# A change to a kernel

A Trainium2 kernel in raw Bass. Each change is traced through the code before it is run; then its result is given, and at the end why.

## The inputs

From the reference program:

~~~python
kernel_name = 'mk_decoder_preln_d4_seqx_r8_54ed21'
~~~

The reference program's inputs, by name, type and shape:

~~~text
x: float32 [4, 256, 256]
ctx_2048: float32 [4, 256, 256]
L0_attn_Wq: float32 [256, 512]
L0_attn_Wk: float32 [256, 256]
L0_attn_Wv: float32 [256, 256]
L0_attn_Wo: float32 [512, 256]
L0_ffn_up_kernel: float32 [256, 1024]
L0_ffn_up_bias: float32 [1024]
L0_ffn_down_kernel: float32 [1024, 256]
L0_ffn_down_bias: float32 [256]
L1_attn_ln1_g: float32 [256]
L1_attn_ln1_b: float32 [256]
L1_attn_ln2_g: float32 [256]
L1_attn_ln2_b: float32 [256]
L1_attn_tm_w: float32 [256]
L1_attn_tm_u: float32 [256]
L1_attn_tm_mu_r: float32 [256]
L1_attn_tm_mu_k: float32 [256]
L1_attn_tm_mu_v: float32 [256]
L1_attn_tm_Wr: float32 [256, 256]
L1_attn_tm_Wk: float32 [256, 256]
L1_attn_tm_Wv: float32 [256, 256]
L1_attn_tm_Wout: float32 [256, 256]
L1_attn_cm_mu_r: float32 [256]
L1_attn_cm_mu_k: float32 [256]
L1_attn_cm_Wr: float32 [256, 256]
L1_attn_cm_Wk: float32 [256, 256]
L1_attn_cm_Wv: float32 [256, 256]
L1_xattn_gamma: float32 []
L1_ffn_down_w: float32 [256, 128]
L1_ffn_down_b: float32 [128]
L1_ffn_up_w: float32 [128, 256]
L1_ffn_up_b: float32 [256]
L1_ffn_router_w: float32 [256, 8]
L1_ffn_router_b: float32 [8]
L1_ffn_shared_w1: float32 [128, 128]
L1_ffn_shared_b1: float32 [128]
L1_ffn_shared_w2: float32 [128, 128]
L1_ffn_shared_b2: float32 [128]
L1_ffn_core_w: float32 [256, 256]
L1_ffn_core_b: float32 [256]
L1_ffn_e0_w1: float32 [128, 128]
L1_ffn_e0_b1: float32 [128]
L1_ffn_e0_w2: float32 [128, 128]
L1_ffn_e0_b2: float32 [128]
L1_ffn_e1_w1: float32 [128, 256]
L1_ffn_e1_b1: float32 [256]
L1_ffn_e1_w2: float32 [256, 128]
L1_ffn_e1_b2: float32 [128]
L1_ffn_e2_w1: float32 [128, 384]
L1_ffn_e2_b1: float32 [384]
L1_ffn_e2_w2: float32 [384, 128]
L1_ffn_e2_b2: float32 [128]
L1_ffn_e3_w1: float32 [128, 512]
L1_ffn_e3_b1: float32 [512]
L1_ffn_e3_w2: float32 [512, 128]
L1_ffn_e3_b2: float32 [128]
L1_ffn_e4_w1: float32 [128, 128]
L1_ffn_e4_b1: float32 [128]
L1_ffn_e4_w2: float32 [128, 128]
L1_ffn_e4_b2: float32 [128]
L1_ffn_e5_w1: float32 [128, 256]
L1_ffn_e5_b1: float32 [256]
L1_ffn_e5_w2: float32 [256, 128]
L1_ffn_e5_b2: float32 [128]
L1_ffn_e6_w1: float32 [128, 384]
L1_ffn_e6_b1: float32 [384]
L1_ffn_e6_w2: float32 [384, 128]
L1_ffn_e6_b2: float32 [128]
L1_ffn_e7_w1: float32 [128, 512]
L1_ffn_e7_b1: float32 [512]
L1_ffn_e7_w2: float32 [512, 128]
L1_ffn_e7_b2: float32 [128]
L2_attn_wq: float32 [256, 256]
L2_attn_wk: float32 [256, 64]
L2_attn_wv: float32 [256, 64]
L2_attn_wo: float32 [256, 256]
L2_ffn_router_w: float32 [16, 256]
L2_ffn_w_gate: float32 [16, 256, 176]
L2_ffn_w_up: float32 [16, 256, 176]
L2_ffn_w_down: float32 [16, 176, 256]
L2_ffn_sh_gate: float32 [256, 704]
L2_ffn_sh_up: float32 [256, 704]
L2_ffn_sh_down: float32 [704, 256]
L2_ffn_sh_gate_w: float32 [256, 1]
L3_attn_wq: float32 [256, 256]
L3_attn_wk: float32 [256, 64]
L3_attn_wv: float32 [256, 64]
L3_attn_wo: float32 [256, 256]
L3_xattn_w: float32 [256]
L3_xattn_u: float32 [256]
L3_ffn_W_up: float32 [1024, 256]
L3_ffn_W_gate: float32 [1024, 256]
L3_ffn_W_down: float32 [256, 1024]
~~~

## The kernel

This version passes the check below. Parts that the changes do not touch are left out, as marked.

~~~python
from contextlib import ExitStack
import numpy as np
import concourse.bass as bass
from concourse import mybir
F32 = mybir.dt.float32
BF16 = mybir.dt.bfloat16
U32 = mybir.dt.uint32
ALU = mybir.AluOpType
ACT = mybir.ActivationFunctionType
AX = mybir.AxisListType.X
P = 128
B, T, D = 4, 256, 256
TT = B * T // P
KD = D // P
CH = 512
NCH = B * T // CH
TPC = CH // P
# ... lines 18 to 52 left out
A_AT, A_N = columns(A_SIZES)
B_AT, B_N = columns(B_SIZES)
L_AT, L_N = columns(L_SIZES)
# ... lines 56 to 84 left out
        first = d % 2 == 0 if paired else d < hd // 2
# ... lines 86 to 110 left out
def build_decoder(nc, x, ctx, wa, wb, wl, w2s, w2u, w2d, vec, rowv, const, out):
    es = ExitStack()
    def sb(name, shape, dt=F32):
        return es.enter_context(nc.sbuf_tensor(name, shape, dt))
    def sem(name):
        return es.enter_context(nc.semaphore(name))
    X = sb("X", [P, TT, D])
    H = sb("H", [P, TT, D])
# ... lines 119 to 121 left out
    WA = sb("WA", [P, A_N])
# ... lines 123 to 129 left out
    WB = wb_store.enter_context(nc.sbuf_tensor("WB", [P, B_N], F32))
    PS = es.enter_context(nc.psum_tensor("PS", [P, 8, 512], F32))
# ... lines 132 to 139 left out
    wB = lambda name, k=None: part(WB, B_AT, name, k)
    wL = lambda name, k=None: part(WA, L_AT, name, k)
# ... lines 142 to 165 left out
    S = {n: sem(n) for n in names}
    done = dict.fromkeys(names, 0)
# ... lines 168 to 175 left out
    for name, (before, ended) in OVER.items():
        S[name] = S[before]
        done[name] = ended
# ... lines 179 to 182 left out
    def loads(sp):
# ... lines 184 to 186 left out
        last = A_AT["wr"][0]
        first = A_AT["o0"][0]
# ... lines 189 to 206 left out
    def warm(pe, bank, n):
        for _ in range(n):
            pe.matmul(PS[:, bank, :].rearrange("p (a n) -> p a n", a=4), identb[:],
                      identb[:].rearrange("p (a n) -> p a n", a=1).to_broadcast([P, 4, P]), start=True, stop=True)
    def norm_steps(st, src, dst, dstT=None, first=False, rows=None, pre=None, copies=None, parts=None, tbank=None, begun=True):
# ... lines 212 to 220 left out
        tbank = tbank or (lambda g: g)
        two = lambda g: slice(2 * g, 2 * g + 2)
        turned = lambda g: PS[:, tbank(g), :].rearrange("p (k n) -> p k n", k=KD)
        left = lambda g: dstT(slice(0, KD), g)
        split = lambda j, g: parts[:, j, :, g * 256:(g + 1) * 256]
        def begin():
# ... lines 227 to 234 left out
        def columns(eng, g):
# ... lines 236 to 239 left out
        def tokens(eng, g):
            eng.wait_ge(S["normed"], d["normed"] + 2 * g + 2)
        def measure(dve, g):
# ... lines 243 to 253 left out
        def apply(dve, g):
# ... lines 255 to 260 left out
        def rest_of(dve, g):
            dve.wait_ge(S["part_first"], d["part_first"] + g + 1)
            dve.tensor_tensor(left(g), turned(g), split(0, g), ALU.subtract).then_inc(S["part_rest"], 1)
        def third(dve, g):
# ... lines 265 to 276 left out
        def vector_rest(dve):
# ... lines 278 to 304 left out
        def root(act, g):
# ... lines 306 to 309 left out
        def copy(act, g):
# ... lines 311 to 313 left out
            else:
                act.activation(split(0, g), turned(g), ACT.Copy).then_inc(S["part_first"], 1)
        def second(act, g):
            act.wait_ge(S["part_rest"], d["part_rest"] + g + 1)
            act.activation(split(1, g), left(g), ACT.Copy).then_inc(S["part_second"], 1)
# ... lines 319 to 328 left out
        def product(pe, g):
            lhs, rhs, nk = rows
            for t in (2 * g, 2 * g + 1):
                for k in range(nk):
                    last = pe.matmul(PS[:, 4 + g, t % 2 * D:(t % 2 + 1) * D], lhs(k, t), rhs(k), start=k == 0, stop=k == nk - 1)
                last.then_inc(S["o_proj"], 1)
        def turn(pe, g):
            if first and g == 0:
                pe.wait_ge(S["ident_in"], 16)
            tokens(pe, g)
            for k in range(KD):
                for j in range(2):
                    last = pe.transpose(PS[:, tbank(g), k * 256 + j * P:k * 256 + (j + 1) * P],
                                        dst[:, 2 * g + j, k * P:(k + 1) * P], ident)
            last.then_inc(S["turned"], 1)
# ... lines 344 to 350 stand in the diff
            ps = PS[:, 4 + g, :].rearrange("p (t n) -> p t n", t=2)
            if gate is None:
                link(dve, dve.tensor_tensor(v, ps, v, ALU.add), "dve_chain")
# ... lines 354 to 359 left out
    BEGUN = 2
    def to_HT(k, g):
        return HT[:, k, g * 256:(g + 1) * 256]
    def capped_attention(QT, KT, V, wo, scale, softcap, after):
# ... lines 364 to 368 left out
        with ExitStack() as st:
            def tmp(name, shape, dt=F32):
                return st.enter_context(nc.sbuf_tensor(name + tag, shape, dt))
# ... lines 372 to 380 left out
            with nc.Block() as block:
                @block.tensor
                def _(pe):
                    def score(p):
# ... lines 385 to 387 left out
                        for n in range(2):
                            for h in range(2):
# ... lines 390 to 392 left out
                                last = pe.matmul(scores(p)[:, h, n * T:n * T + T - n * P], k, q, start=True, stop=True,
                                                 skip_group_check=True, tile_position=(at, 0))
                        last.then_inc(S["cap_scores"], 1)
                    def product(g):
# ... lines 397 to 404 left out
                        for what in range(2):
                            for n in range(2):
                                for s in range(4):
                                    at = 32 * s
                                    src = PT[:, (2 * g + s // 2) % 6, s % 2, n * T:n * T + T - n * P]
                                    if what == 0:
                                        lhs = V[:, 2 * b + n, (u // 2) * P + at:(u // 2) * P + at + 32]
                                        last = pe.matmul(values(g)[at:at + 32, n * P:T], lhs, src, start=n == 0, stop=n == 1,
                                                         skip_group_check=True, tile_position=(0, at))
                                    else:
                                        last = pe.matmul(sums(b)[at:at + 32, n * P:T], ones8[:, u, :], src,
                                                         start=u == 0 and n == 0, stop=u == UNITS - 1 and n == 1,
                                                         skip_group_check=True, tile_position=(0, at))
# ... lines 418 to 504 left out
    def shifted_attention(hd, causal, scale, queries, keys, values, output, gamma=None, norm=None, ready=None, prepare=None,
# ... lines 506 to 514 left out
        with ExitStack() as st:
            def tmp(name, shape, dt=F32):
                return st.enter_context(nc.sbuf_tensor(name + tag, shape, dt))
# ... lines 518 to 520 left out
            if r == 1:
                M4, R4, S4 = (tmp(x, [P, 2, 2, 4]) for x in ("MA", "MB", "MC"))
                MR = tmp("MR", [P, 2, T], BF16)
# ... lines 524 to 533 left out
            turned = PS[:, 2, 0:P].bitcast(BF16)
# ... lines 535 to 1037 left out
    def project_paired(w, hd, V, spread, arrived=None, begun=None, **norm_of):
# ... lines 1039 to 1136 left out
    def grouped_attention(layer, w, hd, scale, arrived=None, turned=False, copies=None, **norm_of):
        QT = HT
        st = ExitStack()
# ... lines 1140 to 1158 left out
    def self_attention(layer, w, nq, hd, scale, softcap, arrived, beside):
        st = ExitStack()
        QT = st.enter_context(nc.sbuf_tensor(f"QT{layer}", [P, nq, B * T], F32))
        KT = st.enter_context(nc.sbuf_tensor(f"KT{layer}", [P, 2, B * T], F32))
        V = st.enter_context(nc.sbuf_tensor(f"V{layer}", [P, TT, D], F32))
        project(w, nq, hd, QT, KT, V, beside, arrived, first=masks)
        norm = norm_steps(st, X, H)
# ... lines 1166 to 1238 left out
        turn = {m + 2: m for m in range(early)}
# ... lines 1240 to 1284 left out
        return dict(begin=begin, tensor=beside_tensor, vector=beside_vector, scalar=beside_scalar, turn=turned_over, copy=copied)
# ... lines 1286 to 1299 left out
                    def go_up(i, c):
                        if i == 0:
                            norm["columns"](pe, 2 * c + 1)
                        if i >= 1:
                            pe.wait_ge(S["act_out"], d["act_out"] + NCH * (i - 1) + c + 1)
                        for k in range(KD):
                            for j in range(3):
                                last = pe.matmul(PS[:, 2 * c + 1, :], up(i, k), parts[:, j, k, c * CH:(c + 1) * CH],
                                                 start=k == 0 and j == 0, stop=k == KD - 1 and j == 2)
                        last.then_inc(S["up_ps"], 1)
# ... lines 1310 to 1315 left out
                    def last_down(c):
                        for j, name in enumerate(("pr_first", "pr_second", "pr_third")):
                            pe.wait_ge(S[name], d[name] + NCH * (n - 1) + c + 1)
                            for q in range(TPC):
                                last = down_step(n - 1, c, q, j)
                        last.then_inc(S["down_ps"], 1)
                    def down_step(i, c, q, j):
                        t = c * TPC + q
                        return pe.matmul(PS[:, 4 + t // 2, (t % 2) * D:(t % 2 + 1) * D], AP_[:, j, c, q * P:(q + 1) * P],
                                         down(i), start=False, stop=i == n - 1 and j == 2, skip_group_check=True)
# ... lines 1326 to 1351 left out
                        dve.tensor_tensor(AP_[:, 2, m % NCH], a, AP_[:, 1, m % NCH], ALU.subtract).then_inc(S["pr_third"], 1)
# ... lines 1353 to 1389 left out
    def mixing():
# ... lines 1391 to 1393 left out
        with ExitStack() as st:
# ... lines 1395 to 1401 left out
            EK = tmp("EK", [P, KD, B * T])
# ... lines 1403 to 1414 left out
            with nc.Block() as block:
# ... lines 1416 to 1531 left out
                def _(pe):
# ... lines 1533 to 1539 left out
                    def product(g, n, w, bank):
# ... lines 1541 to 1639 left out
                def _(act):
                    def root(which, g, at):
# ... lines 1642 to 1673 left out
                    def gates(g):
# ... lines 1675 to 1686 left out
                    for g in range(B + 3):
                        if g < B:
                            keep(g)
                        if 1 <= g <= B:
                            root(1, g - 1, 2)
                        if 3 <= g <= B + 2:
                            pad_second(g - 3)
                        if g == 5:
                            squares(0)
                            gates(0)
                    for g in range(1, B):
                        squares(g)
                        gates(g)
                    for g in range(B):
# ... lines 1701 to 1707 stand in the diff
        owner = [e for e in range(E1) for _ in range(FB1[e])]
        work = [(f, c) for f in (NF, *range(NF)) for c in range(NCH)]
        NWK = len(work)
        CORE = (2, 3, 6, 7)
        with ExitStack() as st:
            def tmp(name, shape, dt=F32):
                return st.enter_context(nc.sbuf_tensor(name + tag, shape, dt))
            G, LG, PRB, RK = (tmp(x, [P, TT, E]) for x in ("G", "LG", "PRB", "RK"))
            r1, r2 = (tmp(x, [P, TT]) for x in ("ra", "rb"))
            GT, GH, MT = (tmp(x, [P, B * T]) for x in ("GT", "GH", "MT"))
            C1, C2 = (MT[:, j * TT * E * E:(j + 1) * TT * E * E].rearrange("p (t e f) -> p t e f", t=TT, e=E) for j in range(2))
            GB = tmp("GB", [P, E, B * T])
            cc = tmp("cc", [P, 4])
            bsum = tmp("bsum", [P, D])
# ... lines 1722 to 1727 stand in the diff
            with nc.Block() as block:
                @block.sync
                def _(sp):
                    sp.wait_ge(S["gates_copied"], d["gates_copied"] + 1)
                    sp.dma_start(gate_rows[0:E, :], GT[0:E, :]).then_inc(S["gates_sent"], 16)
                    sp.wait_ge(S["gates_sent"], d["gates_sent"] + 16)
# ... lines 1734 to 1737 left out
                def _(pe):
                    def go_up(n):
                        f, c = work[n]
                        if n < 2:
                            pe.wait_ge(S["narrow_gelu"], c + 1)
                        else:
                            pe.wait_ge(S["act_out"], d["act_out"] + n - 1)
                        w = wB("w1")[:, f * P:(f + 1) * P] if f < NF else wB("sh1")
                        pe.matmul(PS[:, n % 2, :], w, GH[:, c * CH:(c + 1) * CH], start=True, stop=True).then_inc(S["up_ps"], 1)
                    def go_down(n):
                        f, c = work[n]
                        pe.wait_ge(S["mult_out"], d["mult_out"] + n + 1)
                        w = wB("w2")[:, f * P:(f + 1) * P] if f < NF else wB("sh2")
                        pe.matmul(PS[:, 4 + c, :], w, HB[:, n % 4, :], start=n < NCH, stop=n >= NWK - NCH
                                  ).then_inc(S["down_ps"], 1)
# ... lines 1753 to 1775 left out
                    route(1).then_inc(S["route_logits"], 1)
# ... lines 1777 to 1779 left out
                    warm(pe, 5, 8)
                    pe.wait_ge(S["gates"], d["gates"] + 1)
                    for t in range(TT):
                        last = pe.transpose(PS[0:E, 4 + t // 4, (t % 4) * P:(t % 4 + 1) * P], G[:, t, :], ident)
                    last.then_inc(S["turned"], 1)
# ... lines 1785 to 1787 left out
                    for n in range(NWK):
                        if n + 2 < NWK:
                            go_up(n + 2)
# ... lines 1791 to 1802 stand in the diff
                        act.wait_ge(S["narrow"], c + 1)
                        act.activation(GH[:, c * CH:(c + 1) * CH], PS[:, 2 + c, :], ACT.Gelu, bias=vv("b_down1")
                                       ).then_inc(S["narrow_gelu"], 1)
                    narrow_gelu(0)
                    norm["copy"](act, 2)
                    norm["copy"](act, 3)
                    act.wait_ge(S["dve_mark"], d["dve_mark"] + 1)
                    act.activation(PRB[:], PRB[:], ACT.Exp).then_inc(S["act_mark"], 1)
                    act.wait_ge(S["dve_mark"], d["dve_mark"] + 2)
                    act.activation(LG[:], LG[:], ACT.Exp).then_inc(S["act_mark"], 1)
                    narrow_gelu(1)
                    act.activation(GX, HT[:], ACT.Gelu).then_inc(S["core_gelu"], 1)
                    for n, (f, c) in enumerate(work):
                        act.wait_ge(S["up_ps"], d["up_ps"] + n + 1)
                        if n >= 4:
# ... lines 1818 to 1823 stand in the diff
                    norm["tokens"](pool, TT // 2 - 1)
                    pool.wait_ge(S["row_sum"], 1)
                    pool.wait_ge(S["gates"], d["gates"] + 1)
                    row = bsum[:].rearrange("p (a n) -> p a n", a=1).to_broadcast([P, TT, D])
                    pool.tensor_tensor(X[:], X[:], row, ALU.add).then_inc(S["row_added"], 1)
                @block.vector
                def _(dve):
                    L = lambda ins: link(dve, ins, "dve_chain")
                    def add(g):
                        dve.wait_ge(S["o_proj"], d["o_proj"] + g + 1)
                        v = X[:, 2 * g:2 * g + 2, :]
                        ps = PS[:, CORE[g], :].rearrange("p (t n) -> p t n", t=2)
                        dve.tensor_tensor(v, ps, v, ALU.add).then_inc(S["x_added"], 1)
# ... lines 1837 to 1839 left out
                    dve.wait_ge(S["route_logits"], d["route_logits"] + 1)
# ... lines 1841 to 1843 left out
                    dve.tensor_tensor(PRB[:], LG[:], wide(r1), ALU.subtract).then_inc(S["dve_mark"], 1)
                    dve.wait_ge(S["act_mark"], d["act_mark"] + 1)
# ... lines 1846 to 1849 left out
                    dve.tensor_tensor(LG[:], PRB[:], wide(r2), ALU.subtract).then_inc(S["dve_mark"], 1)
# ... lines 1851 to 1859 left out
                    dve.wait_ge(S["act_mark"], d["act_mark"] + 2)
# ... lines 1861 to 1863 left out
                    dve.tensor_tensor(G[:], LG[:], wide(r2), ALU.mult).then_inc(S["gates"], 1)
                    dve.wait_ge(S["turned"], d["turned"] + 1)
                    dve.tensor_copy(GT[0:E, :].rearrange("p (a n) -> p a n", a=2), PS[0:E, 4:6, :]).then_inc(S["gates_copied"], 1)
# ... lines 1867 to 1871 left out
                    for n, (f, c) in enumerate(work):
# ... lines 1873 to 1876 left out
                        dve.wait_ge(S["act_out"], d["act_out"] + n + 1)
                        if n >= 4:
                            dve.wait_ge(S["down_ps"], d["down_ps"] + n - 3)
                        if f < NF:
                            ins = dve.scalar_tensor_tensor(HB[:, n % 4, :], HA[:, n % 4, :], gelu_b1[:, f:f + 1],
                                                           GB[:, owner[f], c * CH:(c + 1) * CH], ALU.subtract, ALU.mult)
# ... lines 1883 to 1898 stand in the diff
        PAIRS = TT * TOP2
        reused = {"placed": "cap_tanh", "weighed": "cap_exp", "built": "cap_masked", "located": "cap_pv", "coded": "cap_scores",
                  "hidden_turned": "cap_copied", "hidden_copied": "cap_wide"}
        for name, before in reused.items():
            S[name] = S[before]
            done[name] = done[before]
        with ExitStack() as st:
            def tmp(name, shape, dt=F32):
                return st.enter_context(nc.sbuf_tensor(name + tag, shape, dt))
# ... lines 1908 to 1912 left out
            AO, MO = (tmp(x, [P, NCH, CH]) for x in ("AO", "MO"))
# ... lines 1914 to 1956 left out
            with nc.Block() as block:
# ... lines 1958 to 1985 left out
                def _(pe):
                    def go_up(i, c, halves=(0, 1)):
                        if 0 in halves:
                            if c == 0:
                                pe.wait_ge(S[f"w_slot{i % RING2}"], 16 * (i // RING2 + 1))
                            if i == FRONT:
                                pe.wait_ge(S["mult_out"], d["mult_out"] + routed(NBLK - 1))
                            elif i >= 1:
                                pe.wait_ge(S["mult_out"], d["mult_out"] + units(i - 1, c))
                        last_half = 0 if i == NSH - 1 else 1
                        for half in halves:
                            if half > last_half:
                                continue
                            for k in range(KD):
                                last = pe.matmul(PS[:, 2 * c + half, :], chunk(i, half)[:, k * P:(k + 1) * P],
                                                 HT[:, k, c * CH:(c + 1) * CH], start=k == 0, stop=k == KD - 1)
                            if half == last_half:
                                last.then_inc(S["up_ps"], 1)
                    def go_down(i, c):
# ... lines 2005 to 2007 left out
                        for j in range(TPC):
                            t = c * TPC + j
                            last = pe.matmul(PS[:, 4 + t // 2, (t % 2) * D:(t % 2 + 1) * D], MO[:, c, j * P:(j + 1) * P],
                                             chunk(i, 2), start=i in (0, FRONT) and t % 2 == 0, stop=i in (FRONT - 1, NSH - 1),
                                             skip_group_check=True)
# ... lines 2013 to 2019 left out
                    def count(pe):
# ... lines 2021 to 2024 left out
                        for t in range(1, TT):
                            pe.matmul(PS[:, 7, t * E2:n], ones[:], m[:, 0:(TT - t) * E2], start=False, stop=t == TT - 1,
                                      skip_group_check=True)
                        for t in range(TT):
                            last = pe.matmul(PS[:, 7, n:n + E2], ones[:], m[:, t * E2:(t + 1) * E2], start=False, stop=t == TT - 1,
                                             skip_group_check=True)
# ... lines 2031 to 2129 left out
                def _(act):
# ... lines 2131 to 2138 left out
                    def turned(b):
# ... lines 2140 to 2186 left out
                def _(dve):
# ... lines 2188 to 2195 left out
                        dve.tensor_tensor(MO[0:n, c], ps, AO[0:n, c], ALU.mult).then_inc(S["mult_out"], 1)
# ... lines 2197 to 2202 left out
                        dve.tensor_tensor(HID[:, b % 2, 0:I2], up_bank(b)[:, I2:2 * I2], AE[:, b % 2], ALU.mult).then_inc(S["mult_out"], 1)
# ... lines 2204 to 2222 left out
                    dve.tensor_tensor(PRB, LB, wide(r1), ALU.subtract).then_inc(S["dve_mark"], 1)
# ... lines 2224 to 2245 left out
                    dve.tensor_copy(CNT[:], PS[:, 7, 0:(TT + 1) * E2]).then_inc(S["gates_copied"], 1)
# ... lines 2247 to 2322 left out
                    for g in range(BEGUN):
                        if g == 0:
                            dve.wait_ge(S["down_ps"], d["down_ps"] + units(NSH - 1, 0))
# ... lines 2326 to 2329 left out
                def _(pool):
                    def gather(b):
                        j = b % RINGX
                        if b >= RINGX:
                            pool.wait_ge(S["turned"], d["turned"] + b - RINGX + 1)
# ... lines 2335 to 2344 left out
                    for b in range(NBLK):
                        if b + RINGX + AHEAD < NBLK:
                            gather(b + RINGX + AHEAD)
# ... lines 2348 to 2354 stand in the diff
                return st.enter_context(nc.sbuf_tensor(name + tag, shape, dt))
            O, PN, QN = (tmp(x, [P, KD, B, T + 1]) for x in ("O", "PN", "QN"))
            KEEP, EK, EV, AO, EN, NV = (tmp(x, [P, KD, B, T]) for x in ("KEEP", "EK", "EV", "AO", "EN", "NV"))
# ... lines 2358 to 2363 stand in the diff
            old = lambda a, b: a[:, :, b, 0:T]
            pair = lambda bank: PS[:, bank, :].rearrange("p (k t) -> p k t", k=KD)
            dens, nums = (lambda b: pair(b % 2)), (lambda b: pair(2 + b % 2))
            with nc.Block() as block:
                @block.vector
                def _(dve):
                    def gaps(b):
                        norm["columns"](dve, b)
# ... lines 2372 to 2388 left out
                    def olds(b):
                        dve.wait_ge(S["old_exp"], b + 1)
                        dve.wait_ge(S["totals"], 2 * KD * b + KD)
                        dve.tensor_tensor(EK[:, :, b, :], AO[:, :, b, :], old(QN, b), ALU.mult).then_inc(S["old_sums"], 1)
                        if b == 0:
                            dve.wait_ge(S["totals"], 2 * KD * (b + 1))
                            dve.tensor_tensor(KEEP[:, :, b, :], AO[:, :, b, :], old(PN, b), ALU.mult).then_inc(S["old_values"], 1)
# ... lines 2396 to 2411 left out
                    norm["apply"](dve, 2)
                    gaps(1)
                    norm["apply"](dve, 3)
                    for b in range(B):
# ... lines 2416 to 2418 left out
                            gaps(2)
                        else:
                            quotients(b - 1)
# ... lines 2422 to 2427 stand in the diff
                        pool.wait_ge(S["new_exp"], b + 1)
                        if b:
                            pool.wait_ge(S["old_sums"], b + 1)
                            pool.wait_ge(S["totals"], 2 * KD * (b + 1))
                            pool.tensor_tensor(KEEP[:, :, b, :], AO[:, :, b, :], old(PN, b), ALU.mult).then_inc(S["old_values"], 1)
# ... lines 2433 to 2439 left out
                def _(act):
                    def exps(b):
# ... lines 2442 to 2449 left out
                        def exp(n):
                            a, name = ((KEEP, "keep_exp"), (EK, "key_exp"), (AO, "old_exp"), (EN, "new_exp"))[n]
# ... lines 2452 to 2455 left out
                        exp(1)
                        excess(((AO, 1.0, u), (EN, -1.0, nu)))
                        exp(2)
# ... lines 2459 to 2465 stand in the diff
                    exps(0)
                    norm["copy"](act, 2)
                    exps(1)
                    norm["copy"](act, 3)
                    exps(2)
                    copy(0)
# ... lines 2472 to 2477 stand in the diff
                        pe.wait_ge(S["old_sums"], b + 1)
                        pe.wait_ge(S["new_exp"], b + 1)
                        if b >= 2:
# ... lines 2481 to 2491 left out
                    def turn(b):
                        for j in range(2):
                            pe.matmul(PS[:, 4 + b, j * D:(j + 1) * D], ident, X[:, 2 * b + j, :], start=j == 0, stop=False,
                                      skip_group_check=True)
                        pe.wait_ge(S["quotients"], b + 1)
                        for j in range(2):
                            for k in range(KD):
                                last = pe.matmul(PS[:, 4 + b, j * D + k * P:j * D + (k + 1) * P], EV[:, k, b, j * P:(j + 1) * P], ident,
                                                 start=False, stop=True, skip_group_check=True)
                        last.then_inc(S["turned"], 1)
                    norm["tensor"](pe)
                    sums(0)
                    for b in range(1, B):
# ... lines 2505 to 2512 stand in the diff
        at = L_N + RING2 * 3 * D
        exact = [a.bitcast(BF16) for a in (WA[:, at:at + 1024], mats[0][:, 0:1024], mats[0][:, 1024:2048])]
        pieces = [(j, slice(m * CH, (m + 1) * CH)) for j in range(3) for m in range(NPC)]
        rs = sb("rs", [P, 3 * NPC])
        total = sb("total", [P, 4])
        SC = sb("SC", [P, 4])
        th = sb("th", [P, 2, 4])
# ... lines 2520 to 2525 left out
        def over_partitions(pe, at):
            pe.wait_ge(S["abs_sums"], len(pieces))
            pe.matmul(at[:, 0:len(pieces)], cst("ones"), rs[:], start=False, stop=True, skip_group_check=True).then_inc(S["abs_total"], 1)
        def scales(dve, at):
# ... lines 2530 to 2532 left out
            L(dve.tensor_scalar(SC[:, 0:3], total[:, 0:3], 1.0 / (F3 * D), 1e-8, ALU.mult, ALU.add))
            L(dve.tensor_scalar(th[:, 0, 0:3], SC[:, 0:3], 0.5, None, ALU.mult))
            L(dve.tensor_scalar(th[:, 1, 0:3], SC[:, 0:3], -0.5, None, ALU.mult))
        def replace(dve, scratch, n):
            if n < len(pieces):
                j, c = pieces[n]
                w = mats[j][:, c]
# ... lines 2540 to 2546 stand in the diff
        with ExitStack() as st:
            def tmp(name, shape, dt=F32):
# ... lines 2549 to 2555 stand in the diff
                def _(pe):
                    def go_up(i, c):
                        if i == 0:
                            norm["columns"](pe, 2 * c + 1)
                        if i >= 1:
                            pe.wait_ge(S["mult_out"], d["mult_out"] + NCH * (i - 1) + c + 1)
                        for half, w in enumerate((up, gate)):
                            for k in range(KD):
                                for j in range(3):
                                    last = pe.matmul(PS[:, 2 * c + half, :], w[:, k, i * P:(i + 1) * P],
                                                     parts[:, j, k, c * CH:(c + 1) * CH], start=k == 0 and j == 0,
                                                     stop=k == KD - 1 and j == 2)
                        last.then_inc(S["up_ps"], 1)
# ... lines 2569 to 2580 stand in the diff
                        warm(pe, 3, 4)
# ... lines 2582 to 2595 stand in the diff
                            act.wait_ge(S["mult_out"], d["mult_out"] + NCH * (i - 1) + c + 1)
                        act.activation(AO[:, c], PS[:, 2 * c, :], ACT.Silu, scale=SC[:, 0:1]).then_inc(S["act_out"], 1)
                    def first(i, c):
                        act.wait_ge(S["mult_out"], d["mult_out"] + NCH * i + c + 1)
                        if i >= 1:
                            act.wait_ge(S["down_ps"], d["down_ps"] + NCH * (i - 1) + c + 1)
                        act.activation(MP[:, 0, c], MO[:, c], ACT.Copy).then_inc(S["pr_first"], 1)
                    def second(i, c):
# ... lines 2604 to 2610 stand in the diff
                            silu(*work[m + 1])
# ... lines 2612 to 2618 stand in the diff
                        if i >= 1:
                            dve.wait_ge(S["pr_third"], d["pr_third"] + m - NCH)
                        dve.scalar_tensor_tensor(MO[:, c], PS[:, 2 * c + 1, :], SC[:, 1:2], AO[:, c], ALU.mult, ALU.mult
                                                 ).then_inc(S["mult_out"], 1)
                    def rest_of(i, c):
                        dve.wait_ge(S["pr_first"], d["pr_first"] + NCH * i + c + 1)
                        dve.tensor_tensor(MO[:, c], MO[:, c], MP[:, 0, c], ALU.subtract).then_inc(S["pr_rest"], 1)
                    def third(i, c):
                        dve.wait_ge(S["pr_second"], d["pr_second"] + NCH * i + c + 1)
                        dve.tensor_tensor(MP[:, 2, c], MO[:, c], MP[:, 1, c], ALU.subtract).then_inc(S["pr_third"], 1)
# ... lines 2629 to 2635 left out
                    for g in range(TT // 2):
                        if g % 2 == 0:
                            dve.wait_ge(S["down_ps"], d["down_ps"] + NCH * (n - 1) + g // 2 + 1)
                        v = X[:, 2 * g:2 * g + 2, :]
                        ps = PS[:, 4 + g, :].rearrange("p (t n) -> p t n", t=2)
                        dve.scalar_tensor_tensor(v, ps, SC[:, 2:3], v, ALU.mult, ALU.add).then_inc(S["x_added"], 1)
                @block.sync
                def _(sp):
                    for g in range(TT // 2):
                        sp.wait_ge(S["x_added"], d["x_added"] + g + 1)
                        sp.dma_start(tok(out)[:, 2 * g:2 * g + 2, :], X[:, 2 * g:2 * g + 2, :]).then_inc(S["out_done"], 16)
# ... lines 2647 to 2649 left out
    def cross16(copied, following):
# ... lines 2651 to 2653 left out
        def copies(act, g):
            norm["tokens"](act, g)
            masked_heads(act, stores["queries"], H[two(g)], hd, two(g)).then_inc(S["heads_copied"], 1)
# ... lines 2657 to 2665 left out
        left, norm = copied(copies)
# ... lines 2667 to 2674 left out
        left.close()
    def layers():
        left, norm, QT = self_attention(0, {"q": wA("q0", KD), "k": wA("k0", KD),
                                  "v": wA("v0", KD), "o": wA("o0", 4)}, 4, 32, D ** -0.5, softcap=50.0,
                              arrived=(S["a_in"], 16), beside=quantise_fp4())
        split = QT[:].rearrange("p j n -> p (j n)").bitcast(BF16)[:, 0:3 * KD * B * T].rearrange("p (i k n) -> p i k n", i=3, k=KD)
        following = norm_steps(None, X, H, to_HT, tbank=lambda g: (1, 3, 0, 2)[g], parts=split)
        cross_attention(32, norm=norm, following=following)
        mlp(F0 // P, up=lambda i, k: up0[:, k, i * P:(i + 1) * P], down=lambda i: dn0[:, i, :], bias=vv("b_up0"), norm=following)
        left.close()
# ... lines 2685 to 2703 stand in the diff
    k = w.shape[0] // P
    return w.reshape(k, P, -1).transpose(1, 0, 2).reshape(P, -1)
def column_of(v):
    return v.reshape(-1, P).T
# ... lines 2708 to 2716 left out
def layout(i):
# ... lines 2718 to 2732 left out
    gate, up = wide(n["L2_ffn_sh_gate"]), wide(n["L2_ffn_sh_up"])
    down = np.concatenate([n["L2_ffn_sh_down"], np.zeros((pad, D), np.float32)])
    halves = lambda w: w.reshape(KD, P, NSH, P).transpose(2, 1, 0, 3).reshape(NSH, P, KD * P)
    w2s = np.ascontiguousarray(np.concatenate([halves(gate), halves(up), down.reshape(NSH, P, D)], axis=2))
    both = w2s[NSH - 1, :, 0:2 * KD * P].reshape(P, 2, KD, P)
# ... lines 2738 to 2763 left out
~~~

## The check

Each version is built for the chip and then run in the instruction-level simulator with its race detector on. The run must end, and the outputs must be finite and agree with the reference within bounds. A version can fail by a data race, a semaphore race, a deadlock, NaN or inf, wrong values, a read of memory that it has not written, or a refusal by the build. The simulator fills memory that was never written with NaN and refuses most reads of bytes that still belong to an earlier tile.

## Change 1, to the kernel above

~~~diff
--- before.py
+++ after.py
@@ -344,7 +344,7 @@
         def tensor(pe):
             for g in range(G):
                 turn(pe, g)
-        return dict(rest_of=rest_of, parts=parts, vector_rest=vector_rest, scalar_rest=scalar_rest, begin=begin, root=root, copy=copy, measure=measure, apply=apply, vector=vector, scalar=scalar, tensor=tensor, product=product, turn=turn, columns=columns, tokens=tokens)
+        return dict(rest_of=rest_of, third=third, second=second, parts=parts, vector_rest=vector_rest, scalar_rest=scalar_rest, begin=begin, root=root, copy=copy, measure=measure, apply=apply, vector=vector, scalar=scalar, tensor=tensor, product=product, turn=turn, columns=columns, tokens=tokens)
     def add_sums(gate=None):
         def pre(dve, g):
             v = X[:, 2 * g:2 * g + 2, :]
@@ -1701,7 +1701,7 @@
                         root(2, g, 3)
             done["stats"] += 3 * TT
             done["moments"] += 3 * TT
-    def experts1(norm):
+    def experts1(norm, following):
         E = E1
         NF = sum(FB1)
         tag = str(nc.next_id())
@@ -1722,6 +1722,12 @@
             HA, HB = (tmp(x, [P, 4, CH]) for x in ("HA", "HB"))
             GX = H[:].rearrange("p t d -> p (t d)").rearrange("p (k n) -> p k n", k=KD)
             d = dict(done)
+            for name, k in (("gates_sent", 16), ("gates_copied", 1), ("gates", 1), ("turned", 1), ("route_logits", 1), ("act_mark", 2),
+                            ("up_ps", NWK), ("act_out", NWK), ("mult_out", NWK), ("down_ps", NWK), ("dve_mark", 4),
+                            ("o_proj", TT // 2 + TT), ("x_added", TT // 2 + TT)):
+                done[name] += k
+            following["begin"]()
+            last_bank = lambda t: PS[:, (0, 1, 2, 3, 6, 7, 0, 1)[t], 0:D]
             wide = lambda a: a[:].rearrange("p (t e) -> p t e", e=1).to_broadcast([P, TT, E])
             logits = PS[:, 4, 0:TT * E].rearrange("p (t e) -> p t e", e=E)
             router = wB("router", KD)
@@ -1791,12 +1797,19 @@
                         if n == 0:
                             pe.wait_ge(S["gates_copied"], d["gates_copied"] + 1)
                         go_down(n)
-                    pe.wait_ge(S["dve_mark"], d["dve_mark"] + 3)
+                    pe.wait_ge(S["x_added"], d["x_added"] + TT // 2)
                     for t in range(TT):
-                        if t >= 4:
-                            pe.wait_ge(S["x_added"], d["x_added"] + TT // 2 + t - 3)
-                        pe.matmul(PS[:, t % 4, 0:D], MT[:, t * P:(t + 1) * P], wB("up"), start=True, stop=True
+                        if t % TPC == 0:
+                            pe.wait_ge(S["dve_mark"], d["dve_mark"] + 3 + t // TPC)
+                        if t >= 6:
+                            pe.wait_ge(S["x_added"], d["x_added"] + TT // 2 + t - 5)
+                        pe.matmul(last_bank(t), MT[:, t * P:(t + 1) * P], wB("up"), start=True, stop=True
                                   ).then_inc(S["o_proj"], 1)
+                    pe.wait_ge(S["x_added"], d["x_added"] + TT // 2 + 4)
+                    warm(pe, 2, 4)
+                    for g in range(BEGUN):
+                        following["turn"](pe, g)
+                        warm(pe, 2, 4)
                 @block.scalar
                 def _(act):
                     def narrow_gelu(c):
@@ -1818,6 +1831,10 @@
                             act.wait_ge(S["mult_out"], d["mult_out"] + n - 3)
                         b = vv("b1")[:, f:f + 1] if f < NF else vv("b_sh1")
                         act.activation(HA[:, n % 4, :], PS[:, n % 2, :], ACT.Gelu, bias=b).then_inc(S["act_out"], 1)
+                    for g in range(BEGUN):
+                        following["root"](act, g)
+                    for g in range(BEGUN):
+                        following["copy"](act, g)
                 @block.gpsimd
                 def _(pool):
                     pool.tensor_tensor(bsum[:], rv("b_up1"), rv("b_core"), ALU.add).then_inc(S["row_sum"], 1)
@@ -1883,16 +1900,22 @@
                         else:
                             ins = dve.tensor_scalar(HB[:, n % 4, :], HA[:, n % 4, :], 0.1, None, ALU.mult)
                         ins.then_inc(S["mult_out"], 1)
-                    dve.wait_ge(S["down_ps"], d["down_ps"] + NWK)
-                    dve.tensor_scalar(MT[:].rearrange("p (a n) -> p a n", a=2), PS[:, 4:6, :], cc[:, 2:3], None,
-                                      ALU.add).then_inc(S["dve_mark"], 1)
-                    for t in range(TT):
+                    def add_last(t):
                         dve.wait_ge(S["o_proj"], d["o_proj"] + TT // 2 + t + 1)
-                        dve.tensor_tensor(X[:, t, :], X[:, t, :], PS[:, t % 4, 0:D], ALU.add).then_inc(S["x_added"], 1)
-            for name, k in (("gates_sent", 16), ("gates_copied", 1), ("gates", 1), ("turned", 1), ("route_logits", 1), ("act_mark", 2),
-                            ("up_ps", NWK), ("act_out", NWK), ("mult_out", NWK), ("down_ps", NWK), ("dve_mark", 3),
-                            ("o_proj", TT // 2 + TT), ("x_added", TT // 2 + TT)):
-                done[name] += k
+                        dve.tensor_tensor(X[:, t, :], X[:, t, :], last_bank(t), ALU.add).then_inc(S["x_added"], 1)
+                    for c in range(NCH):
+                        dve.wait_ge(S["down_ps"], d["down_ps"] + NWK - NCH + c + 1)
+                        dve.tensor_scalar(MT[:, c * CH:(c + 1) * CH], PS[:, 4 + c, :], cc[:, 2:3], None, ALU.add
+                                          ).then_inc(S["dve_mark"], 1)
+                    for g in range(BEGUN):
+                        add_last(2 * g)
+                        add_last(2 * g + 1)
+                        dve.wait_ge(S["x_added"], d["x_added"] + TT // 2 + 2 * g + 2)
+                        following["measure"](dve, g)
+                    for g in range(BEGUN):
+                        following["apply"](dve, g)
+                    for t in range(2 * BEGUN, TT):
+                        add_last(t)
     def experts2(norm, following, sums, over_partitions, scales, replace):
         tag = str(nc.next_id())
         FRONT = 3
@@ -2348,7 +2371,7 @@
                         pool.wait_ge(S["evacuated"], d["evacuated"] + b + 1)
                         pool.indirect_dma_start(chosen, bass.IndirectOffsetOnAxis(DEST[:, b:b + 1], 0), YB[:, b % RINGE, :], None,
                                                 bounds_check=SPARE_ROW - 1, oob_is_err=False).then_inc(S[f"out_slot{b % RINGE}"], 16)
-    def wkv_scan(left, norm):
+    def wkv_scan(left, norm, following):
         tag = str(nc.next_id())
         with ExitStack() as st:
             def tmp(name, shape, dt=F32):
@@ -2358,6 +2381,9 @@
             nw, nu = (tmp(x, [P, KD]) for x in ("nw", "nu"))
             d = dict(done)
             done["dve_chain"] += 5
+            done["turned"] += B
+            done["x_added"] += B
+            following["begin"]()
             K = HT[:].rearrange("p k (b t) -> p k b t", t=T)
             V = CXT[:].rearrange("p k (b t) -> p k b t", t=T)
             w, u = vv("w3"), vv("u3")
@@ -2422,6 +2448,9 @@
                         if b == 1:
                             gaps(3)
                     quotients(B - 1)
+                    for g in range(BEGUN):
+                        dve.wait_ge(S["x_added"], d["x_added"] + g + 1)
+                        following["measure"](dve, g)
                 @block.gpsimd
                 def _(pool):
                     for b in range(B):
@@ -2459,7 +2488,8 @@
                         exp(3)
                     def copy(b):
                         act.wait_ge(S["turned"], d["turned"] + b + 1)
-                        act.activation(X[:, 2 * b:2 * b + 2, :], PS[:, 4 + b, :].rearrange("p (t n) -> p t n", t=2), ACT.Copy)
+                        act.activation(X[:, 2 * b:2 * b + 2, :], PS[:, 4 + b, :].rearrange("p (t n) -> p t n", t=2), ACT.Copy
+                                       ).then_inc(S["x_added"], 1)
                     norm["copy"](act, 0)
                     norm["root"](act, 3)
                     norm["copy"](act, 1)
@@ -2472,6 +2502,8 @@
                     exps(3)
                     for b in range(1, B):
                         copy(b)
+                    for g in range(BEGUN):
+                        following["root"](act, g)
                 @block.tensor
                 def _(pe):
                     def sums(b):
@@ -2505,8 +2537,6 @@
                         sums(b)
                         turn(b - 1)
                     turn(B - 1)
-            done["turned"] += B
-        left.close()
     def ternary():
         mats = [wL(x) for x in ("up3", "gate3", "dn3")]
         NPC = 2048 // CH
@@ -2540,7 +2570,7 @@
                 link(dve, dve.tensor_scalar(scratch, w, th[:, 1, j:j + 1], None, ALU.is_lt), "dve_chain")
                 link(dve, dve.scalar_tensor_tensor(exact[j][:, c], w, th[:, 0, j:j + 1], scratch, ALU.is_gt, ALU.subtract), "dve_chain")
         return exact, SC, sums, over_partitions, scales, replace
-    def ternary_mlp(exact, SC, parts):
+    def ternary_mlp(exact, SC, norm):
         up, gate = (a.rearrange("p (k n) -> p k n", k=KD) for a in exact[0:2])
         down = exact[2].rearrange("p (i n) -> p i n", n=D)
         n = F3 // P
@@ -2549,7 +2579,7 @@
                 return st.enter_context(nc.sbuf_tensor(name, shape, dt))
             AO, MO = tmp("AO3", [P, NCH, CH]), tmp("MO3", [P, NCH, CH])
             MP = tmp("MP3", [P, 3, NCH, CH], BF16)
-            norm = norm_steps(st, X, H, to_HT, parts=parts, tbank=lambda g: 4 + g)
+            parts = norm["parts"]
             d = dict(done)
             with nc.Block() as block:
                 @block.tensor
@@ -2569,12 +2599,20 @@
                     def go_down(i, c):
                         pe.wait_ge(S["pr_third"], d["pr_third"] + NCH * i + c + 1)
                         for q in range(TPC):
-                            t = c * TPC + q
                             for j in range(3):
-                                last = pe.matmul(PS[:, 4 + t // 2, (t % 2) * D:(t % 2 + 1) * D], MP[:, j, c, q * P:(q + 1) * P],
-                                                 down[:, i, :], start=i == 0 and t % 2 == 0 and j == 0, stop=i == n - 1 and j == 2,
-                                                 skip_group_check=True)
+                                last = down_step(i, c, q, j)
                         last.then_inc(S["down_ps"], 1)
+                    def last_down(c):
+                        for j, name in enumerate(("pr_first", "pr_second", "pr_third")):
+                            pe.wait_ge(S[name], d[name] + NCH * (n - 1) + c + 1)
+                            for q in range(TPC):
+                                last = down_step(n - 1, c, q, j)
+                        last.then_inc(S["down_ps"], 1)
+                    def down_step(i, c, q, j):
+                        t = c * TPC + q
+                        return pe.matmul(PS[:, 4 + t // 2, (t % 2) * D:(t % 2 + 1) * D], MP[:, j, c, q * P:(q + 1) * P],
+                                         down[:, i, :], start=i == 0 and t % 2 == 0 and j == 0, stop=i == n - 1 and j == 2,
+                                         skip_group_check=True)
                     warm(pe, 3, 8)
                     for g in range(TT // 2):
                         norm["turn"](pe, g)
@@ -2582,14 +2620,14 @@
                     warm(pe, 3, 6)
                     for c in range(NCH):
                         go_up(0, c)
-                    for i in range(n):
+                    for i in range(n - 1):
                         for c in range(NCH):
-                            if i + 1 < n:
-                                go_up(i + 1, c)
+                            go_up(i + 1, c)
                             go_down(i, c)
+                    for c in range(NCH):
+                        last_down(c)
                 @block.scalar
                 def _(act):
-                    norm["scalar"](act)
                     def silu(i, c):
                         act.wait_ge(S["up_ps"], d["up_ps"] + NCH * i + c + 1)
                         if i >= 1:
@@ -2604,7 +2642,18 @@
                         act.wait_ge(S["pr_rest"], d["pr_rest"] + NCH * i + c + 1)
                         act.activation(MP[:, 1, c], MO[:, c], ACT.Copy).then_inc(S["pr_second"], 1)
                     work = [(i, c) for i in range(n) for c in range(NCH)]
+                    norm["copy"](act, 0)
+                    norm["copy"](act, 1)
+                    norm["second"](act, 0)
+                    norm["root"](act, 2)
+                    norm["second"](act, 1)
+                    norm["root"](act, 3)
+                    act.activation(AO[:, 0, 0:1], SC[:, 0:1], ACT.Silu)
+                    norm["copy"](act, 2)
+                    norm["copy"](act, 3)
+                    norm["second"](act, 2)
                     silu(*work[0])
+                    norm["second"](act, 3)
                     for m, w in enumerate(work):
                         first(*w)
                         if m + 1 < len(work):
@@ -2612,7 +2661,20 @@
                         second(*w)
                 @block.vector
                 def _(dve):
-                    norm["vector"](dve)
+                    for g in range(BEGUN):
+                        norm["apply"](dve, g)
+                    norm["measure"](dve, 2)
+                    norm["rest_of"](dve, 0)
+                    norm["rest_of"](dve, 1)
+                    norm["third"](dve, 0)
+                    norm["measure"](dve, 3)
+                    norm["third"](dve, 1)
+                    norm["apply"](dve, 2)
+                    norm["apply"](dve, 3)
+                    for g in (2, 3):
+                        norm["rest_of"](dve, g)
+                    for g in (2, 3):
+                        norm["third"](dve, g)
                     def mult(i, c):
                         m = NCH * i + c + 1
                         dve.wait_ge(S["act_out"], d["act_out"] + m)
@@ -2685,19 +2747,22 @@
         mixing()
         following = norm_steps(None, X, H, to_HT, tbank=lambda g: 4 + g)
         cross_attention(32, gamma=rv("gamma"), loads=late_loads, following=following)
-        experts1(following)
+        first = norm_steps(None, X, H, to_HT, tbank=lambda g: 4 + g, begun=False)
+        experts1(following, first)
         wb_store.close()
         exact, SC, *scale_work = ternary()
         following = norm_steps(None, X, H, to_HT, tbank=lambda g: 2 + g, begun=False)
         cross16(lambda copies: grouped_attention(2, {"q": wL("q2", KD), "k": wL("k2", KD),
-                                  "v": wL("v2", KD), "o": wL("o2", KD)}, 8, 8 ** -0.5, arrived=(S["late_in"], 16), copies=copies), following)
+                                  "v": wL("v2", KD), "o": wL("o2", KD)}, 8, 8 ** -0.5, arrived=(S["late_in"], 16), copies=copies, begun=first), following)
         second = norm_steps(None, X, H, to_HT, tbank=lambda g: (0, 1, 6, 7)[g], begun=False, pre=add_sums(SGC))
         experts2(following, second, *scale_work)
         left, norm = grouped_attention(3, {"q": wL("q3", KD), "k": wL("k3", KD),
                                   "v": wL("v3", KD), "o": wL("o3", KD)}, 16, 0.25, turned=True, begun=second)
-        wkv_scan(left, norm)
-        parts = sb("parts", [P, 3, KD, B * T], BF16)
-        ternary_mlp(exact, SC, parts)
+        parts = left.enter_context(nc.sbuf_tensor("parts", [P, 3, KD, B * T], BF16))
+        last = norm_steps(None, X, H, to_HT, parts=parts, tbank=lambda g: 4 + g, begun=False)
+        wkv_scan(left, norm, last)
+        ternary_mlp(exact, SC, last)
+        left.close()
     layers()
     es.close()
 def blocks(w):
~~~

### Trace

1. Hunks, in order.
- `norm_steps` also returns `third` and `second`.
- `experts1` takes `following`; the `done` updates move ahead of the block, `dve_mark` +4; `following["begin"]()`; `last_bank` = banks 0,1,2,3,6,7,0,1.
- PE tail: new waits on `x_added` and `dve_mark`, `warm(pe, 2, 4)`, `turn` 0 and 1 into banks 4, 5.
- ACT tail: `root`, `copy` for g = 0, 1.
- DVE tail: `MT` filled per chunk from bank 4+c; `add_last`, `measure`, `apply`.
- `wkv_scan` takes `following`; `turned` += B and `x_added` += B move up front; ACT `copy` increments `x_added`; DVE `measure`, ACT `root` for g = 0, 1; `left.close()` leaves.
- `ternary_mlp`: norm passed in; `down_step`, `last_down`; hand-ordered norm steps; one extra `Silu` on `AO[:, 0, 0:1]` from `SC[:, 0:1]`.
- `layers`: `first`, `last`; `parts` allocated in `left`, which closes at the end.

2. Constants: TT = 8, KD = 2, NCH = 2, TPC = 4, BEGUN = 2. `experts1` DVE increments `dve_mark` 2 + 2 = 4 times and `x_added` 4 + 8 = 12 times, both equal to the new table. `turned`: `d` is copied first, `done` gains 1, then `begin()`. The gate transpose gives d+1 and is issued before `following["turn"]`, so the norm's base is d+1 if `begin` snapshots `done`. The body of `begin` is left out.

3. `MT` chunks. `down_ps` reaches d+n+1 after `go_down(n)`. `work` ends on (f, 0), (f, 1), at n = NWK-2 and NWK-1. Chunk 0 waits NWK-2+0+1 = NWK-1, which is the last write of bank 4; chunk 1 waits NWK. DVE reads bank 4 while PE finishes bank 5, a different bank. PE t = 0 waits `dve_mark` d+3 (columns 0:512, t = 0..3); t = 4 waits d+4. Counts match.

4. `last_bank` reuse.
- t = 0, 1 (banks 0, 1): last read by the Gelu of n = NWK-2, NWK-1. `go_down(NWK-1)` waited `mult_out`, which followed `act_out` NWK. Ordered.
- t = 2..5 (banks 2, 3, 6, 7 = `CORE`): the four `add(g)` reads are covered by `x_added` ≥ d+4. `narrow_gelu` reads precede the ACT loop that `act_out` counts.
- t = 6 (bank 0) waits d+4+1 = d+5, which is `add_last(0)`; t = 7 waits d+6, `add_last(1)`.

5. Does `warm(pe, 2, 4)` clobber bank 2? It follows `x_added` ≥ d+8, which is `add_last(0..3)` done; t = 2 read bank 2. The remaining t = 4..7 use banks 6, 7, 0, 1, so the warm-up writes a free bank. `turn` writes banks 4, 5, whose DVE reads were waited at d+3 and d+4. `tokens` gates on `normed`, raised by `apply`.

6. Cycle? DVE: `add_last(0)`, `(1)`, `measure(0)`, `add_last(2)`, `(3)`, `measure(1)`, `apply(0)`, `apply(1)`. These need `o_proj` up to d+8, and PE t = 0..3 need only `dve_mark` d+3 and `x_added` d+4. ACT `root` needs `measure`; `copy` needs the turns, which PE reaches after t = 7 and d+8. `add_last(4..7)` need only matmuls issued before the turns. No printed loop closes. `measure` reads `X` after the wait on d+4+2g+2.

7. `apply` writes `H` while `GX` aliases `H`; `copy` writes `HT`. The readers of `GX` and `HT` lie in left-out lines; the `GX` Gelu precedes the ACT loop, and `x_added` d+4 follows the core product. `pool`'s add on `X` signals `row_added`, whose wait is left out. How `project_paired` treats `begun=first` is also left out; `begun` is a printed parameter.

8. `wkv_scan`. `copy(b)` waits `turned` d+b+1 and increments `x_added`, four times, equal to += B. DVE waits d+g+1 before `measure(g)`, which covers `X[:, 2g:2g+2]`. `copy(1)` needs `turn(1)`, needing `quotients` 2, raised before DVE's tail. `root` comes after all copies. `begin()` follows `turned` += 4, so the base sits past these four. `measure` 2, 3 run in the next block; what `nc.Block()` orders at its edge is not printed. `norm`'s remaining steps run earlier on the same engines than `following`'s, which keeps the counts sequential.

9. Allocation. `parts` is 3·2·1024·2 = 12288 bytes, now live through `wkv_scan`; `left` is now live under `AO3`, `MO3`, `MP3` (4096 + 4096 + 6144 bytes). It is entered and closed in stack order. The total cannot be formed.

10. `last_down`. With i = n-1 the order is j outer, q inner; each j waits its own part. `MP[:, 0]` and `MP[:, 1]` are final after `first` and `second`. `start` is true only at i == 0, reached in `go_down` with the earlier order, given n > 1 (2048 columns over KD = 2 give F3 = 1024, n = 8). `down_ps` totals 7·2 + 2 = 16 = NCH·n, and the final wait 14 + g//2 + 1 gives 15, 16.

11. Hand-ordered norm. Turn 0, 1 need `apply` 0, 1, first on DVE. `copy(0)`, `copy(1)` feed `rest_of(0)`, `(1)`; `second(0)` feeds `third(0)`; `root(2)` needs `measure(2)`, issued earlier. `second(1)` precedes `root(3)`, which needs `measure(3)`, placed before `third(1)`. `apply` 2, 3 release turns 2, 3, then `copy`, `rest_of`, `second(2)`. `silu(0,0)` needs `go_up(0,0)`, which waits `columns(1)`, met by groups 0 and 1. It stands before `second(3)`, but `third(3)` gates only `go_up(0,1)`. Each semaphore rises in g order. Could `go_down(0,0)` write bank 4 or 5 under a norm reader? It follows `go_up(0,1)`, which waited `columns(3)`.

12. The extra `Silu`. Operands are SBUF fp32, one column, legal. `SC[:, 0:3]` is written by `scales` in `experts2`. It writes `AO[:, 0, 0:1]` with no increment. The next writer is `silu(0,0)` on ACT: `act.activation(AO[:, c], ...)`, c = 0, the same bytes. Does anything order the two writes? Between them stand `copy(2)`, `copy(3)`, `second(2)`. `second(2)` waits `part_rest` d+3, raised by `rest_of(2)`, which waited `part_first` d+3, raised on completion of `copy(2)`, an ACT instruction issued after the extra `Silu`. The Trainium skill (PSUM — Partial Sum Buffer) states that the ScalarE queue is strict FIFO and that engine-attached increments fire on completion; it does not state completion order for ScalarE outright. So the chain orders the writes only if ACT retires in order. DVE's `mult` reads `AO[:, 0]` after `act_out` d+1, so the value read is the real one. This stays a possible race, not a certain one.

13. Weighing. No fault is certain in the printed lines: counts, banks and wait chains close. Possible ones, by rank: the double write of `AO[:, 0, 0:1]`, SBUF space from step 9, and unseen base counts in `begin`. The riskiest access is the extra `Silu`, closed by the `part_rest` wait in `second(2)` through `copy(2)`'s increment. The forecast is a pass.

Verdict before the run: it passes the check (chance of passing: 66 in 100).

### Result

The version passed the check. It also gave the right result on a Trainium2 chip.

## Why change 1 passed

A near version failed with a data race:

~~~text
PsumBankConflict: PSUM bank conflict (core 0): PE WRITE(PS) and the earlier DVE READ(PS) both use PSUM bank 0, partitions 0-31, and nothing orders them: the earlier instruction is DVE instruction #719 and engine PE is only synchronized with DVE instructions through #718.
Prior Instruction I-5281 : DVE TensorTensor wait:S[o_proj]>=5 out=[dt.float32@X_set:[[2048, 128], [1, 256]]] in=[dt.float32@X_set:[[2048, 128], [1, 256]], dt.float32@PS_set:[[4096, 128], [1, 256]]] op=AluOpType.add  update:S[x_added]++1
[cut]
~~~

From that version to this one:

~~~diff
--- before.py
+++ after.py
@@ -1728,5 +1728,5 @@
                 done[name] += k
             following["begin"]()
-            last_bank = lambda t: PS[:, t % 4, t // 4 * D:(t // 4 + 1) * D]
+            last_bank = lambda t: PS[:, (0, 1, 2, 3, 6, 7, 0, 1)[t], 0:D]
             wide = lambda a: a[:].rearrange("p (t e) -> p t e", e=1).to_broadcast([P, TT, E])
             logits = PS[:, 4, 0:TT * E].rearrange("p (t e) -> p t e", e=E)
@@ -1802,10 +1802,13 @@
                         if t % TPC == 0:
                             pe.wait_ge(S["dve_mark"], d["dve_mark"] + 3 + t // TPC)
+                        if t >= 6:
+                            pe.wait_ge(S["x_added"], d["x_added"] + TT // 2 + t - 5)
                         pe.matmul(last_bank(t), MT[:, t * P:(t + 1) * P], wB("up"), start=True, stop=True
                                   ).then_inc(S["o_proj"], 1)
-                    warm(pe, 6, 4)
+                    pe.wait_ge(S["x_added"], d["x_added"] + TT // 2 + 4)
+                    warm(pe, 2, 4)
                     for g in range(BEGUN):
                         following["turn"](pe, g)
-                        warm(pe, 6, 4)
+                        warm(pe, 2, 4)
                 @block.scalar
                 def _(act):
~~~

The fragile place is PSUM bank reuse in the `experts1` tail, where PE writes `last_bank(t)` and DVE reads it in `add_last`. The rule comes from the Trainium skill (PSUM — Partial Sum Buffer), and the message agrees: two engines in one bank and quadrant collide even at different columns.

The near version used `PS[:, t % 4, t // 4 * D:(t // 4 + 1) * D]`. There t = 4 writes bank 0, columns 256:512, and its latest wait on DVE is `dve_mark` d+4. That increment comes from the second `tensor_scalar` into `MT`, likely DVE #718. The next DVE instruction is `add_last(0)`, which reads bank 0, columns 0:256. I-5281 (#719) has its form: an add of 256 columns of `X` and `PS`, a wait on `o_proj` ≥ 5 (d+5 with d = 0) and an increment of `x_added`. The message does not print the PE instruction; t = 4 is the only printed PE write of bank 0 in this tail after t = 0.

This version maps t to banks 0, 1, 2, 3, 6, 7, 0, 1, so t = 0..5 share no bank. The reuses are held by `if t >= 6: pe.wait_ge(S["x_added"], d["x_added"] + TT // 2 + t - 5)`: t = 6 waits d+5 (`add_last(0)`), and t = 7 waits d+6 (`add_last(1)`). `warm(pe, 2, 4)` follows the wait for d+8, by which `add_last(2)` has read bank 2; no run that warms bank 2 without that wait is shown. The earlier kernel guarded `t % 4` with its `t >= 4` wait.

The trace in hindsight. Step 4 decided it, with step 5; the counts d+4, d+5, d+6 and d+8 recount correctly. Step 13 ranked the extra `Silu` riskiest, but the near run points to the bank reuse.

Step 1 is false in one place: "`x_added` += B move up front". That line is new in `wkv_scan`; only `turned` += B moved.

Steps 2, 7, 8, 9 and 11 rested on left-out lines: `begin`, the readers of `GX` and `HT`, the block edge, the space total, `columns`. The result settles that the space fits and the base counts work. The race detector accepted the two `AO[:, 0, 0:1]` writes; the chip run was right but does not prove ScalarE completion order in general.

To carry over. When a change remaps matmul outputs over PSUM banks or drops a wait in such a loop, list the bank of every trip. Check that each PE write into a bank waits for the other engine's earlier read of that bank, even when the columns differ.
